# A change to a kernel

A Trainium2 kernel in raw Bass. Each change is traced through the code before it is run; then its result is given, and at the end why.

## The inputs

The reference program's inputs, by name, type and shape:

~~~text
L0_attn_x: float32 [2, 1024, 256]
L0_attn_slope_rate: float32 [16, 1, 1]
L0_attn_W_qkvu: float32 [1024, 256]
L0_attn_W_out: float32 [256, 256]
L0_ffn_wg: float32 [8, 256]
L0_ffn_sh_gate: float32 [512, 256]
L0_ffn_sh_up: float32 [512, 256]
L0_ffn_sh_down: float32 [256, 512]
L0_ffn_ex_gate: float32 [8, 512, 256]
L0_ffn_ex_up: float32 [8, 512, 256]
L0_ffn_ex_down: float32 [8, 256, 512]
L0_c: float32 [2, 256]
L0_wmod: float32 [256, 1536]
~~~

## The kernel

This version passes the check below. Parts that the changes do not touch are left out, as marked.

~~~python
import numpy as np
from contextlib import ExitStack
import concourse.bass as bass
from concourse import mybir
P = 128
B, S, D = 2, 1024, 256
KD = D // P
NH, DH = 16, 16
HP = P // DH
NT = B * S // P
NC = S // P
NE, FF, NSH = 8, 512, 8
KF = FF // P
# ... lines 14 to 17 left out
SHARED_AT = NE * SLOT + 4 * NH * P
NG = TOP * NT + NE - 1
ROW = 2 * D + 4
ACC = B * S + P
LN_EPS, RMS_EPS = 1e-5, 1e-6
GT = 4
XPOOL = 3
RT_PICKED, RT_DONE = 17, 35
def build(nc, t):
# ... lines 27 to 29 left out
    with ctx:
        def sb(name, shape, dt=f32):
            return ctx.enter_context(nc.sbuf_tensor(name, shape, dt))
        def sem(name):
            return ctx.enter_context(nc.semaphore(name))
        wx = sb("wx", [P, SHARED_AT + SLOT], bf16)
        att = wx[:, 0:NE * SLOT].bitcast(f32)
        at = [0]
        def in_att(n):
# ... lines 39 to 49 stand in the diff
        kh = [wqkvu[:, b, 0:2 * D].rearrange("p (k n) -> p k n", n=P) for b in range(2)]
        woutg = sb("woutg", [P, B, KD, D])
        kept = sb("kept", [P, KEPT])
        kept_at = dict(zip(KEPT_PARTS, np.cumsum([0, *KEPT_PARTS.values()]).tolist()))
        def keep(name):
            return kept[:, kept_at[name]:kept_at[name] + KEPT_PARTS[name]]
        ident, ones, rev, tok1, dummy = (keep(n) for n in ("ident", "ones", "rev", "tok1", "dummy"))
# ... lines 57 to 65 left out
        dk = sb("dk", [P, NH, DH])
        nsl = sb("nsl", [P, NH + KD])
# ... lines 68 to 70 left out
        mv1 = sb("mv1", [P, NT, 2])
        rs1 = sb("rs1", [P, 3, NT])
        st2 = sb("st2", [P, 2, 6])
        mv2 = sb("mv2", [P, 2, 2])
        rs2 = sb("rs2", [P, 2, 6])
        logit = sb("logit", [P, NT, NE])
        wmod = h2s[:].rearrange("p t d -> p (t d)").bitcast(f32)[:, 0:KD * 6 * D].rearrange("p (k n) -> p k n", k=KD)
        epst = sb("epst", [P, 2])
        tmp = sb("tmp", [P, 11 * 2 * D + D + ROW - 2 * D])
        used = [0]
        def carve(n, dt=f32):
            words = n if dt == f32 else n // 2
            used[0] += words
            return tmp[:, used[0] - words:used[0]] if dt == f32 else tmp[:, used[0] - words:used[0]].bitcast(dt)
        def two(n=D):
# ... lines 86 to 96 stand in the diff
        sg = [carve(FF) for _ in range(2)]
        hf = [carve(FF) for _ in range(2)]
        hs = [carve(2 * FF, bf16) for _ in range(2)]
        yb = [carve(D) for _ in range(2)]
        hsT = [carve(2 * FF, bf16) for _ in range(2)]
        score = wx[:, NE * SLOT:SHARED_AT].bitcast(f32)
        decay = score[:, 0:NH * P].rearrange("p (h n) -> p h n", h=NH)
        sd = score[:, NH * P:2 * NH * P].rearrange("p (j h n) -> p j h n", j=4, h=4)
        def stage(x, q):
            if isinstance(x, int):
                at_ = (x + 1) * SLOT + 2 * q * PIECE
                return wx[:, at_:at_ + 2 * PIECE].bitcast(f32)
            return wx[:].bitcast(f32)[:, bass.ds((x + 1) * (SLOT // 2) + q * PIECE, PIECE)]
        early_stage = qT.rearrange("p k n -> p (k n)")
        rt = wqkvu[:].rearrange("p k n -> p (k n)")
# ... lines 112 to 118 left out
        lm, ex, pr, eq, pick, m1, m2, pr2, pos = (route3() for _ in range(9))
        gbw = [rt[:, i * D:(i + 1) * D] for i in range(2)]
        mx, sm, rsm, p1, f1, p2, f2, den, rden = (route(NT) for _ in range(9))
# ... lines 122 to 129 left out
        wrow = sb("wrow", [P, B, NG])
        zer = sb("zer", [P, 2])
        dst_i = sb("dst_i", [P, NG], u32)
        ustrict = sb("ustrict", [P, P], bf16)
        onesb = sb("onesb", [P, P], bf16)
        jt = sb("jt", [1, NG])
        cbc = h2s[:].rearrange("p t d -> p (t d)").bitcast(f32)[:, KD * 6 * D:KD * (6 * D + B * P)].rearrange(
# ... lines 137 to 147 stand in the diff
        early = sd.rearrange("p j h n -> p (j h n)").rearrange("p (a b c n) -> p a b c n", a=2, b=B, c=2)
        sgn, mag = early[:, 0], early[:, 1]
        def half(bank, at, n=P):
# ... lines 151 to 157 stand in the diff
        s = {n: sem("s_" + n) for n in names}
        s_xg = [sem(f"s_xg{i}") for i in range(2)]
        s_x = [sem(f"s_xin{g}") for g in range(NT // GT)]
# ... lines 161 to 166 stand in the diff
                c, b = (c - 1, 1) if b == 0 else (c, 0)
            elif k == 2:
                c = c - 1
            if isinstance(c, int) and not (0 <= c < NC):
                return None
            return 2 * c + b, c + NC * b, b
        def steps(eng, step, ahead=None):
# ... lines 174 to 176 left out
            with eng.Fori(2, NC) as c:
# ... lines 178 to 183 left out
        def wait(eng, name, value):
            if not isinstance(value, int) or value > 0:
                eng.wait_ge(s[name] if isinstance(name, str) else name, value)
        def loop(eng, count, body):
            body(0)
            with eng.Fori(1, count) as i:
                body(i)
        def cols(tile):
            return bass.ts(tile, P)
# ... lines 193 to 195 left out
        def attention_over(e):
            e.wait_ge(s["le"], NT)
            e.wait_ge(s["lo"], NT)
            e.wait_ge(s["kvv"], KD * NT)
        def pipeline(eng, step, between=None, begin=-1):
# ... lines 201 to 205 left out
            with eng.Fori(LO, MID, 2) as f:
# ... lines 207 to 233 left out
        def _(e):
            e.dma_start(wmod[:], t["wmod"]).then_inc(s["mod"], 16)
            xin = t["x"].rearrange("(t p) d -> p t d", p=P)
            for g in range(NT // GT):
                e.dma_start(xres[:, GT * g:GT * (g + 1), :], xin[:, GT * g:GT * (g + 1), :]).then_inc(s_x[g], 16)
            e.dma_start(wqkvu[:], t["wqkvu"]).then_inc(s["w"], 16)
# ... lines 240 to 248 left out
            for j in range(0, NG, per):
                m = min(per, NG - j)
                e.dma_start(rows[:, j:j + m, :], zeros[:, 0:m * ROW // 2].rearrange("p (j d) -> p j d", j=m)).then_inc(s["fill"], 16)
                nfill += 16
            e.dma_start(t["acc"][B * S:ACC, :], zeros[:, 0:D].bitcast(f32)).then_inc(s["fill"], 16)
            e.wait_ge(s["fill"], nfill + 16)
            def step(c, b):
                me = late(c, b, 0)
                if me is None:
                    return
                n, tile, _ = me
                if isinstance(c, int) and n == 0:
                    e.wait_ge(s["qe"], 2 * KD * NT // GT)
                    e.wait_ge(s["z0"], 2)
                wait(e, "sg", 4 * n - 4)
                for h in range(HP):
                    rows = slice(h * DH, (h + 1) * DH)
                    e.dma_start(qbd[b][rows, :, h, :], qT[rows, :, cols(tile)]).then_inc(s_qb[b], 16)
# ... lines 267 to 272 left out
            def load_rows(g, p, routed):
                if routed:
# ... lines 275 to 279 left out
                    e.dma_start(xg[p].bitcast(u32).unsqueeze(1),
                                t["xg"].rearrange("(j p) d -> p j d", p=P)[:, bass.ds(row, 1), :]).then_inc(s_xg[p], 16)
                else:
                    if isinstance(g, int) and g < 2:
                        e.wait_ge(s["lo"], g + 1)
                        e.wait_ge(s["tp"], NT)
                    wait(e, "xe", g - 1)
                    e.dma_start(xg[p][:, 0:2 * D].unsqueeze(1), h2s[:, bass.ds(place(g, p), 1), 0:2 * D]).then_inc(s_xg[p], 16)
            def store_shared(g, p):
                wait(e, "ye", g + 1)
                e.dma_start(t["acc"][0:B * S, :].rearrange("(t p) d -> p t d", p=P)[:, bass.ds(place(g, p), 1), :],
# ... lines 291 to 293 left out
            e.wait_ge(s["kh"], NT)
            e.wait_ge(s["qd"], NT)
            e.wait_ge(s["y"], NT)
            e.wait_ge(s["sg"], 4 * NT)
            load_expert(0)
            load_expert(1)
            e.wait_ge(s["lo"], NT)
# ... lines 301 to 311 left out
            for g, done in ((0, None), (1, None), (2, 4), (3, 3), (4, 2), (5, 1)):
                load_rows(NT + g, g % 2, True)
                if done:
                    store_shared(NT - done, done % 2)
            end = NF - (NF - NT) % 2
            with e.Fori(NT + 6, end, 2) as g:
# ... lines 318 to 320 left out
                load_rows(g, g % 2, True)
            e.wait_ge(s["acc"], 16 * NG)
            for i in range(2):
                half_rows = slice(i * S, (i + 1) * S)
                e.dma_start(t["out"][half_rows, :], t["acc"][half_rows, :]).then_inc(s["out"], 16)
            e.wait_ge(s["out"], 32)
        @block.gpsimd
# ... lines 328 to 335 stand in the diff
                at_ = SHARED_AT
                e.tensor_tensor(wx[:, at_ + weights(q, 1):at_ + weights(q, 1) + PIECE],
                                early_stage[:, q * PIECE:(q + 1) * PIECE],
# ... lines 339 to 359 stand in the diff
                    e.tensor_tensor(xn2[:, p], xn2[:, p], modr[:, p, 2], ALU.mult).then_inc(s["ha"], 1)
                    wait(e, "ha", n + 1)
                    wait(e, "tb", n - 1)
                    wait(e, "hi", n - 1)
                    e.tensor_tensor(h2[:, p], xn2[:, p], modr[:, p, 1], ALU.add).then_inc(s["h2"], 1)
                    wait(e, "hi", n + 1)
                    wait(e, "h2", n + 1)
                    e.tensor_tensor(h2s[:, bass.ds(tile, 1), D:2 * D], h2[:, p:p + 1, :],
                                    h2s[:, bass.ds(tile, 1), 0:D], ALU.subtract).then_inc(s["lo"], 1)
# ... lines 369 to 371 left out
            def split_low(x):
# ... lines 373 to 376 left out
                e.tensor_tensor(wx[:, at_ + weights(q, 1):at_ + weights(q, 1) + PIECE], stage(x, q),
                                wx[:, at_ + weights(q, 0):at_ + weights(q, 0) + PIECE], ALU.subtract).then_inc(s["cvp"], 1)
            def dispatch(which, tiles):
                for n in tiles:
                    e.indirect_dma_start(t["xg"], bass.IndirectOffsetOnAxis(ap=(idx1, idx2)[which][:, n:n + 1], axis=0),
# ... lines 382 to 387 left out
            e.tensor_copy(h2s[:, :, 2 * D:ROW].bitcast(f32), pool_w2).then_inc(s["mt2"], 1)
# ... lines 389 to 392 left out
            for g in range(NG):
# ... lines 394 to 397 left out
                e.indirect_dma_start(t["acc"], bass.IndirectOffsetOnAxis(ap=dst_i[:, g:g + 1], axis=0),
                                     yb[g % 2], None, compute_op=ALU.add).then_inc(s["acc"], 16)
        @block.scalar
        def _(e):
# ... lines 402 to 406 left out
            e.activation(cs[:], cT[:], ACT.Silu).then_inc(s["a0"], 1)
            e.wait_ge(s["v0"], 6)
            e.wait_ge(s["v1"], 2)
            for h in range(NH):
                e.activation(decay[:, h, :], lag[:, :], ACT.Exp, scale=nsl[:, h:h + 1]).then_inc(s["a1"], 1)
            for k in range(KD):
                e.activation(dq[:, k, :], posn[:, 0:P], ACT.Exp, scale=nsl[:, NH + k:NH + k + 1])
# ... lines 414 to 426 stand in the diff
                    g = i + NT // GT // B * b
                    e.wait_ge(s["tp"], GT * (B * i + b) + GT)
                    for k in range(KD):
                        ins = e.activation(hT[:, k, bass.ts(g, GT * P)], ps[:, 6 * b + k, :], ACT.Identity,
                                           scale=modc[:, 1, k, b:b + 1], bias=modc[:, 0, k, b:b + 1])
                    ins.then_inc(s["he"], 1)
            e.wait_ge(s["wl"], NPIECE)
            with e.Fori(0, NT // GT // B) as i:
# ... lines 435 to 468 stand in the diff
                    e.activation(h2s[:, bass.ds(tile, 1), 0:D], h2[:, p:p + 1, :], ACT.Copy).then_inc(s["hi"], 1)
                if (me := late(c, b, 1)) is not None:
                    n, tile, p = me
                    wait(e, "mv2", n + 1)
                    e.activation(rs2[:, p, 2:3], mv2[:, p, 1:2], ACT.Sqrt, bias=epst[:, 0:1]).then_inc(s["sd2"], 1)
                if (me := late(c, b, 2)) is not None:
                    n, tile, p = me
                    wait(e, "tb", n + 1)
                    wait(e, "lg", n - 1)
# ... lines 478 to 483 stand in the diff
                e.activation(wx[:, bass.ds(x * SLOT + weights(q, 0), PIECE)], stage(x, q), ACT.Copy).then_inc(s["cva"], 1)
            def step(f, p, routed=None):
                if (y := tile_at(f, 2, p, routed)) and y[2]:
                    g, q, _ = y
                    wait(e, "ht", g - NT + 1)
                    if not isinstance(g, int) or g >= NT + 2:
                        wait(e, "yd", g - 1)
                    e.activation(hsT[q], ps[:, 5, :].bitcast(bf16), ACT.Copy).then_inc(s["he2"], 1)
                if (y := tile_at(f, 2, p, routed)) and y[2]:
                    g, q, _ = y
                    wait(e, "meta0", g - NT + 1)
                    if not isinstance(g, int) or g >= NT + 2:
                        wait(e, "ye", g - 1)
                    e.activation(gbw[q].unsqueeze(1), modr[:, 0, 3:4, :], ACT.Copy,
                                 scale=wrow[:, 0, bass.ds(g - NT, 1)]).then_inc(s["gw"], 1)
                if (y := tile_at(f, 0, p, routed)):
                    g, q, _ = y
# ... lines 501 to 503 left out
                    e.activation(sg[q], ps[:, 1 + 2 * q, :], ACT.Silu).then_inc(s["sl"], 1)
                    if shared and q == 1:
                        split_high((g - 1) // 2, 2)
                    elif shared and not (isinstance(g, int) and g == 0):
# ... lines 508 to 510 left out
                    if isinstance(g, int) and g == 0:
                        e.wait_ge(s["a"], NT)
                    e.activation(hs[q][:, 0:FF], hf[q], ACT.Copy).then_inc(s["hi2"], 1)
                    if shared and q == 0 and not (isinstance(g, int) and g == 0):
# ... lines 515 to 530 left out
        def _(e):
            e.memset(epst[:, 0:1], LN_EPS).then_inc(s["v1"], 1)
            e.memset(epst[:, 1:2], RMS_EPS).then_inc(s["v1"], 1)
            e.wait_ge(s["c"], 32)
            e.tensor_copy(identb[:], ident[:]).then_inc(s["v0"], 1)
            e.tensor_copy(onesb[:], ones[:]).then_inc(s["v0"], 1)
            e.tensor_scalar(ustrict[:], lag, 1.0, None, ALU.is_ge).then_inc(s["v0"], 1)
            e.tensor_scalar(nsl[:, 0:NH], slr[:, :], -1.0, None, ALU.mult).then_inc(s["v0"], 1)
            e.tensor_scalar(nsl[:, NH:NH + KD], slc[:, :], -1.0, None, ALU.mult).then_inc(s["v0"], 1)
            e.tensor_scalar(npos[:, :], posn[:, P:P + 1], -1.0, None, ALU.mult).then_inc(s["v0"], 1)
# ... lines 541 to 543 left out
            pm = half(6, 0, 2 * KD * B).rearrange("p (a k b) -> p a k b", a=2, k=KD)
            e.tensor_copy(modc[:, 0], pm[:, 0])
            e.tensor_scalar(modc[:, 1], pm[:, 1], 1.0, None, ALU.add).then_inc(s["mc"], 1)
            for g in range(NT // GT):
                e.wait_ge(s_x[g], 16)
                for i in range(GT * g, GT * (g + 1)):
                    e.bn_stats(st1[:, i, :], xres[:, i, :]).then_inc(s["st"], 1)
            e.wait_ge(s["st"], NT)
            for i in range(NT):
                e.bn_aggr(mv1[:, i, :], st1[:, i, :]).then_inc(s["mv"], 1)
            e.wait_ge(s["sdv"], 1)
            e.reciprocal(rs1[:, 1, :], rs1[:, 0, :]).then_inc(s["rs"], 1)
            e.wait_ge(s["rs"], 1)
            e.scalar_tensor_tensor(out=rs1[:, 2, :], in0=mv1[:, :, 0], scalar=-1.0, in1=rs1[:, 1, :],
                                   op0=ALU.mult, op1=ALU.mult).then_inc(s["nm"], 1)
            e.wait_ge(s["nm"], 1)
            def normalise(i):
                for b in range(B):
# ... lines 562 to 569 stand in the diff
            for b in range(B):
                src = ps[:, 2 + 2 * b:4 + 2 * b, :].rearrange("p a (c n) -> p (a c) n", c=2)
                e.tensor_copy(modr[:, b, 1:2, :], src[:, 1:2])
                e.tensor_scalar(modr[:, b, 2:3, :], src[:, 2:3], 1.0, None, ALU.add).then_inc(s["vm"], 1)
                for j in (0, 3):
                    e.tensor_scalar(sgn[:, b, j // 3, :], src[:, j], 0.0, 2.0, ALU.is_ge, ALU.mult).then_inc(s["va"], 1)
                    e.wait_ge(s["va"], 2 * b + j // 3 + 1)
                    e.scalar_tensor_tensor(out=mag[:, b, j // 3, :], in0=sgn[:, b, j // 3, :], scalar=-1.0,
                                           in1=src[:, j], op0=ALU.add, op1=ALU.mult).then_inc(s["vb"], 1)
            e.wait_ge(s["vb"], 2 * B)
            e.tensor_scalar(mag, mag, 0.25, None, ALU.max).then_inc(s["vb"], 1)
            e.wait_ge(s["vb"], 2 * B + 1)
            for b in range(B):
                for j in (0, 3):
                    e.scalar_tensor_tensor(out=modr[:, b, j, :], in0=sgn[:, b, j // 3, :], scalar=-1.0,
                                           in1=mag[:, b, j // 3, :], op0=ALU.add, op1=ALU.mult).then_inc(s["vm"], 1)
            e.wait_ge(s["vm"], 3 * B)
            e.wait_ge(s["w"], 32)
            for b in range(B):
# ... lines 589 to 628 stand in the diff
                    wait(e, "nm2", m - 1)
                if me is not None:
# ... lines 631 to 646 stand in the diff
                        e.scalar_tensor_tensor(out=kv[:, p, k, :], in0=kv[:, p, k, :], scalar=bdec[:, k:k + 1],
                                               in1=um[:, k, :], op0=ALU.mult, op1=ALU.add).then_inc(s["kvv"], 1)
                if pr is not None:
                    wait(e, "nm2", m + 1)
                    wait(e, "h2", m - 1)
                    e.tensor_scalar(xn2[:, q:q + 1, :], xres[:, bass.ds(mt, 1), :], rs2[:, q, 3:4], rs2[:, q, 4:5],
                                    ALU.mult, ALU.add).then_inc(s["xn2"], 1)
            count = [0]
            def link(ins):
                ins.then_inc(s["rt"], 1)
# ... lines 657 to 660 left out
            def routing():
                revb = rev[:, :].unsqueeze(1).to_broadcast([P, NT, NE])
                yield link(e.tensor_reduce(mx, logit[:], AX.X, ALU.max))
                yield link(e.tensor_tensor(lm, logit[:], over(mx), ALU.subtract))
                e.wait_ge(s["rex"], 1)
                yield link(e.tensor_reduce(sm, ex, AX.X, ALU.add))
                yield link(e.reciprocal(rsm, sm))
                yield link(e.tensor_tensor(pr, ex, over(rsm), ALU.mult))
                def first_largest(probs, largest, mark, onehot):
                    yield link(e.tensor_reduce(largest, probs, AX.X, ALU.max))
                    yield link(e.tensor_tensor(eq, probs, over(largest), ALU.is_equal))
                    yield link(e.tensor_tensor(pick, eq, revb, ALU.mult))
                    yield link(e.tensor_reduce(mark, pick, AX.X, ALU.max))
                    yield link(e.tensor_tensor(onehot, revb, over(mark), ALU.is_equal))
                yield from first_largest(pr, p1, f1, m1)
                yield link(e.scalar_tensor_tensor(out=pr2, in0=m1, scalar=-2.0, in1=pr, op0=ALU.mult, op1=ALU.add))
# ... lines 677 to 679 left out
                yield link(e.reciprocal(rden, den))
                meta = h2s[:, :, 2 * D:ROW].bitcast(f32)
                e.tensor_tensor(meta[:, :, 0], p1, rden, ALU.mult)
                e.tensor_copy(meta[:, :, 1], tok1[:])
                e.tensor_tensor(pool_w2[:, :, 0], p2, rden, ALU.mult)
                yield link(e.tensor_copy(pool_w2[:, :, 1], tok1[:]))
                e.wait_ge(s["rp"], 1)
                yield link(e.tensor_scalar(tiles_i, half(5, NT * NE, NE), float(P - 1), None, ALU.add))
                yield link(e.tensor_scalar(tiles_s, tiles_i, 7, None, ALU.arith_shift_right))
                yield link(e.tensor_copy(tiles_f, tiles_s))
                yield link(e.tensor_tensor_scan(tiles_end, ones[:, 0:NE], tiles_f, 0.0, ALU.mult, ALU.add))
# ... lines 691 to 706 left out
            def split_low(x, q):
                wait(e, "cvd", NPIECE * x)
                e.wait_ge(s["cva"], NPIECE * x + q + 1)
                if q == 1:
                    wait(e, "cvp", min(x, XPOOL) if isinstance(x, int) else XPOOL)
                e.tensor_tensor(wx[:, bass.ds(x * SLOT + weights(q, 1), PIECE)], stage(x, q),
                                wx[:, bass.ds(x * SLOT + weights(q, 0), PIECE)], ALU.subtract).then_inc(
                                    s["cvd"], 2 if q == 1 and isinstance(x, int) and x < XPOOL else 1)
            def take_rows(f, p, routed):
                if (y := tile_at(f, -1, p, routed)):
                    g, q, _ = y
                    wait(e, "xt", g + 1)
                    wait(e, "u2", g - 1)
                    e.tensor_copy(xT[q].bitcast(u32), ps[:, 0, 0:D].bitcast(u32)).then_inc(s["xe"], 1)
                if (y := tile_at(f, -1, p, routed)) and y[2]:
                    g, q, _ = y
# ... lines 723 to 726 left out
                    e.tensor_scalar(zer[:, 0:1], m[:, 1:2], 0.0, dummy[:, 0:1], ALU.is_equal, ALU.mult).then_inc(s["ge"], 1)
                    e.tensor_scalar(wrow[:, 1, j], m[:, 1:2], float(S), m[:, 0:1], ALU.is_gt, ALU.mult).then_inc(s["ge"], 1)
# ... lines 729 to 732 left out
            def step(f, p, routed=None):
                if not late_rows(f):
                    take_rows(f, p, routed)
                if (y := tile_at(f, 1, p, routed)):
                    g, q, _ = y
                    wait(e, "hi2", g + 1)
                    e.tensor_tensor(hs[q][:, FF:2 * FF], hf[q], hs[q][:, 0:FF], ALU.subtract).then_inc(s["lo2"], 1)
                if (y := tile_at(f, 0, p, routed)):
                    g, q, _ = y
# ... lines 742 to 746 left out
                    e.tensor_tensor(hf[q], ps[:, 2 + 2 * q, :], sg[q], ALU.mult).then_inc(s["hh"], 1)
# ... lines 748 to 751 left out
                if (y := tile_at(f, 3, p, routed)):
                    g, q, _ = y
                    if y[2]:
                        r = g - NT
                        wait(e, "gw", r + 1)
                        e.scalar_tensor_tensor(out=gbw[q].unsqueeze(1), in0=modr[:, 1, 3:4, :], scalar=wrow[:, 1, bass.ds(r, 1)],
                                               in1=gbw[q].unsqueeze(1), op0=ALU.mult, op1=ALU.add).then_inc(s["gy"], 1)
# ... lines 759 to 764 left out
                        e.tensor_tensor(yb[q], ps[:, 6 + q, 0:D], gbw[q], ALU.mult).then_inc(s["ye"], 1)
                    else:
                        wait(e, s_st[q], 8 * (g - q))
                        wait(e, "yd", g + 1)
                        if isinstance(g, int) and g == 0:
                            e.wait_ge(s["h2"], NT)
                        e.tensor_tensor(yb[q], ps[:, 6 + q, 0:D], modr[:, q, 3, :], ALU.mult).then_inc(s["gy"], 1)
                        wait(e, "gy", g + 1)
                        e.tensor_tensor(yb[q].unsqueeze(1), yb[q].unsqueeze(1), xres[:, bass.ds(place(g, q), 1), :],
# ... lines 774 to 776 left out
            def ahead():
                e.wait_ge(s["u"], NT)
                e.wait_ge(s["in_"], NT)
                e.wait_ge(s["kvv"], KD * NT)
# ... lines 781 to 787 left out
            def extra(f):
                for _ in range(share[f]):
# ... lines 790 to 795 left out
        def _(e):
            e.wait_ge(s["a0"], 1)
            e.wait_ge(s["mod"], 16)
            for a in range(2):
                for k in range(KD):
                    for kk in range(KD):
                        ins = e.matmul(half(6, (a * KD + k) * B, B), wmod[:, kk, (a * KD + k) * P:(a * KD + k + 1) * P],
                                       cs[:, kk, :], start=kk == 0, stop=kk == KD - 1)
            ins.then_inc(s["mr"], 1)
            e.wait_ge(s["ccb"], 1)
            for b in range(B):
                for a in range(2):
                    for kk in range(KD):
                        ins = e.matmul(ps[:, 2 + 2 * b + a, :], cbc[:, kk, b, :],
                                       wmod[:, kk, 2 * D + 512 * a:2 * D + 512 * (a + 1)], start=kk == 0, stop=kk == KD - 1)
            ins.then_inc(s["mr"], 1)
            def turn(i):
                for b in range(B):
                    for j in range(GT):
                        n = GT * (B * i + b) + j
                        e.wait_ge(s["xn"], n + 1)
# ... lines 817 to 823 stand in the diff
            loop(e, NT // GT // B, turn)
            e.wait_ge(s["w"], 32)
            e.wait_ge(s["he"], NT // GT)
            e.wait_ge(s["vm"], 3 * B)
# ... lines 828 to 847 stand in the diff
                if j == 0:
                    wait(e, s_qb[p], 16 * HP * (tile - NC * p + 1))
                k = j // 2
                e.matmul(ps[:, 2 + j % 2, :], kh[p][:, k, :],
                         qbd[p][:, k, 4 * (j % 2):4 * (j % 2) + 4, :].rearrange("p h n -> p (h n)"),
# ... lines 853 to 870 stand in the diff
                if me is not None:
                    n, tile, p = me
# ... lines 873 to 879 stand in the diff
                    for k in range(KD):
# ... lines 881 to 904 stand in the diff
                    wait(e, "le", m2)
                    for k in range(KD):
                        ins = e.transpose(half(4, k * P), h2[:, q2, k * P:(k + 1) * P], ident[:])
                    ins.then_inc(s["tb"], 1)
                if me is not None:
                    wait(e, "kd", n + 1)
                    wait(e, "umm", n)
                    for k in range(KD):
# ... lines 913 to 919 stand in the diff
                    wait(e, "hte", m2 + 1)
                    for k in range(KD):
                        ins = e.matmul(half(4, D), h2T[:, q2, k, :], wg[:, k, :], start=k == 0, stop=k == KD - 1)
                    ins.then_inc(s["lg"], 1)
            def turn_rows(g, p, routed):
                wait(e, s_xg[p], 8 * (g - p) + 16)
                wait(e, "xe", g)
                for m in range(4):
                    ins = e.transpose(ps[:, 0, 0:D].bitcast(bf16)[:, m * P:(m + 1) * P], xg[p][:, m * P:(m + 1) * P], identb[:])
                ins.then_inc(s["xt"], 1)
            def slot(g, routed):
# ... lines 931 to 937 stand in the diff
                for part, name, free in ((0, "g", "sl"), (1, "u2", "hh")):
                    wait(e, free, g - 1)
                    n = 0
                    if not routed:
                        for m in range(KF):
                            for n in range(3 * KD):
                                k, (a, w) = n // 3, PASSES[n % 3]
                                off = at_ + weights(part, w) + k * FF + m * P
                                ins = e.matmul(half(1 + 2 * p + part, m * P), wx[:, off:off + P],
                                               xT[p][:, (2 * a + k) * P:(2 * a + k + 1) * P],
                                               start=n == 0, stop=n == 3 * KD - 1)
                        ins.then_inc(s[name], 1)
                        continue
                    for k in range(KD):
                        for a, w in PASSES:
                            ins = e.matmul(ps[:, 1 + 2 * p + part, :], xT[p][:, (2 * a + k) * P:(2 * a + k + 1) * P],
                                           wx[:, bass.ds(at_ + weights(part, w) + k * FF, FF)],
                                           start=n == 0, stop=n == 3 * KD - 1)
                            n += 1
                    ins.then_inc(s[name], 1)
            def turn_inner(g, p):
                wait(e, "lo2", g + 1)
                wait(e, "he2", g - NT)
                for m in range(2 * KF):
                    ins = e.transpose(ps[:, 5, :].bitcast(bf16)[:, m * P:(m + 1) * P], hs[p][:, m * P:(m + 1) * P], identb[:])
                ins.then_inc(s["ht"], 1)
            def down(g, p, routed):
# ... lines 965 to 972 left out
                for k in range(KF):
                    for a, w in PASSES:
                        ins = e.matmul(ps[:, 6 + p, 0:D], inner[:, (KF * a + k) * P:(KF * a + k + 1) * P],
                                       wx[:, bass.ds(at_ + weights(2, w) + k * D, D)],
                                       start=n == 0, stop=n == 3 * KF - 1)
                        n += 1
                ins.then_inc(s["yd"], 1)
# ... lines 980 to 994 left out
            def rank(f):
# ... lines 996 to 1002 left out
                for k in range(NT):
                    ins = e.matmul(half(5, NT * NE, NE), onesb[:], picked[:, k * NE:(k + 1) * NE],
                                   start=False, stop=k == NT - 1, skip_group_check=True)
                ins.then_inc(s["rp"], 1)
            def ahead():
                e.wait_ge(s["vr"], 3 * NT)
                e.wait_ge(s["kd"], NT)
                e.wait_ge(s["sdm"], 4 * NT)
# ... lines 1011 to 1014 left out
            e.wait_ge(s["x1"], NT)
# ... lines 1016 to 1018 left out
def constants():
# ... lines 1020 to 1022 left out
    return dict(
# ... lines 1024 to 1027 left out
        ident=np.eye(P, dtype=f),
        ones=np.ones((P, P), f),
# ... lines 1030 to 1034 left out
def layout(i):
# ... lines 1036 to 1038 left out
    a = dict(
# ... lines 1040 to 1044 left out
        wqkvu=rows(i["L0_attn_W_qkvu"].T),
# ... lines 1046 to 1059 left out
def kernel(**inputs):
# ... lines 1061 to 1066 left out
    t["xg"] = nc.dram_tensor("dispatched", [NG * P, ROW // 2], mybir.dt.uint32).ap()
# ... lines 1068 to 1072 left out
~~~

## The check

Each version is built for the chip and then run in the instruction-level simulator with its race detector on. The run must end, and the outputs must be finite and agree with the reference within bounds. A version can fail by a data race, a semaphore race, a deadlock, NaN or inf, wrong values, a read of memory that it has not written, or a refusal by the build. The simulator fills memory that was never written with NaN and refuses most reads of bytes that still belong to an earlier tile.

## Change 1, to the kernel above

~~~diff
--- before.py
+++ after.py
@@ -39,11 +39,12 @@
             at[0] += n
             return att[:, at[0] - n:at[0]]
         qT = in_att(KD * B * S).rearrange("p (k n) -> p k n", k=KD)
-        uT = in_att(KD * B * S).rearrange("p (k n) -> p k n", k=KD)
         khT = in_att(2 * KD * B * S).rearrange("p (k n) -> p k n", k=2 * KD)
         kT, hT = khT[:, 0:KD], khT[:, KD:2 * KD]
         qbd = [in_att(KD * HP * P).rearrange("p (k h n) -> p k h n", k=KD, h=HP) for _ in range(2)]
-        vbd = [in_att(NH * P).rearrange("p (h n) -> p h n", h=NH) for _ in range(2)]
+        sp = in_att(NH * P).bitcast(bf16).rearrange("p (a j h n) -> p a j h n", a=2, j=4, h=4)
+        utok = in_att(2 * D).rearrange("p (a n) -> p a n", a=2)
+        vp = in_att(2 * D).bitcast(bf16).rearrange("p (a b n) -> p a b n", a=2, b=2)
         xres = sb("xres", [P, NT, D])
         h2s = sb("h2s", [P, NT, ROW], bf16)
         wqkvu = sb("wqkvu", [P, KD, 4 * D])
@@ -86,11 +87,11 @@
             return carve(2 * n).rearrange("p (a n) -> p a n", a=2)
         def two_t():
             return carve(2 * D).rearrange("p (a k n) -> p a k n", a=2, k=KD)
-        xn = two()
-        carve(ROW - 2 * D)
+        xn = tmp[:, 0:4 * D].rearrange("p (a n) -> p a n", a=4)
+        carve(ROW)
         kdec, vtok, qdec, kv = two(), two(), two_t(), two_t()
         um = carve(D).rearrange("p (k n) -> p k n", k=KD)
-        oT, sq, yT, xn2, h2, h2T = two_t(), two_t(), two_t(), two(), two(), two_t()
+        ytok, sq, yT, xn2, h2, h2T = two(), two(), two_t(), two(), two(), two_t()
         used[0] = 0
         xg = [carve(ROW, bf16) for _ in range(2)]
         xT = [carve(2 * D, bf16) for _ in range(2)]
@@ -137,11 +138,6 @@
             "p (k b n) -> p k b n", k=KD, b=B)
         wout = h2s[:].rearrange("p t d -> p (t d)").bitcast(f32)[:, KD * (6 * D + B * P):KD * (7 * D + B * P)].rearrange(
             "p (k n) -> p k n", k=KD)
-        def diag_ap(t_, k):
-            flat = t_.rearrange("p h n -> p (h n)")
-            n0 = k * HP * P
-            part = flat[:, n0:n0 + HP * P]
-            return bass.AP(part.tensor, part.offset, [part.ap[0], [P + DH, HP], [1, DH]])
         ps = ctx.enter_context(nc.psum_tensor("ps", [P, 8, 512], f32))
         tabs = h2T.rearrange("p a k n -> p (a k n)")
         lag, causal, posn = tabs[:, 0:P], tabs[:, P:2 * P], tabs[:, 2 * P:3 * P + 1]
@@ -151,7 +147,7 @@
             return ps[:, bank, at:at + n]
         names = ("w c0 c mod z0 z1 lz v0 a0 v1 a1 v2 p2 v3 mc mr vm va st mv sdv rs nm xn tp he "
                  "qkp kh qkr qe ue "
-                 "vp vr vb kp kd qd s sdm sg oe u umm kvv in_ sq y a r0 r x1 bs mv2 sd2 rc2 nm2 xn2 ha h h2 hi lo "
+                 "vp vr vb vl kp kd qd yt yte sh slo s sdm sg oe u umm kvv in_ sq y a r0 r x1 bs mv2 sd2 rc2 nm2 xn2 ha h h2 hi lo "
                  "tb hte lg le out cc ccb ge "
                  "cva cvd cvp fill ws wh wl rt rex rp sc1 sc2 mt2 "
                  "xt xe g u2 sl hh hi2 lo2 ht he2 yd ye acc gw gy meta0").split()
@@ -161,6 +157,7 @@
         s_st = [sem(f"s_st{i}") for i in range(2)]
         s_ld = [sem(f"s_ld{q}") for q in range(NPIECE)]
         s_qb = [sem(f"s_qb{i}") for i in range(2)]
+        PASSES = ((0, 0), (0, 1), (1, 0))
         block = ctx.enter_context(nc.Block())
         def late(c, b, k):
             if k == 1:
@@ -328,8 +325,6 @@
         def _(e):
             for b in range(2):
                 e.memset(qbd[b], 0.0).then_inc(s["z0"], 1)
-            for b in range(2):
-                e.memset(vbd[b], 0.0).then_inc(s["z1"], 1)
             e.memset(kv, 0.0).then_inc(s["z1"], 1)
             for q in range(NPIECE):
                 e.wait_ge(s["wh"], q + 1)
@@ -339,21 +334,15 @@
                                 wx[:, at_ + weights(q, 0):at_ + weights(q, 0) + PIECE], ALU.subtract).then_inc(s["wl"], 1)
             def step(c, b):
                 if (me := late(c, b, 0)) is not None:
-                    n, tile, _ = me
+                    n, tile, p = me
                     if isinstance(c, int) and n == 0:
                         e.wait_ge(s["qe"], 2 * KD * NT // GT)
-                        e.wait_ge(s["ue"], KD * NT // GT)
                         e.wait_ge(s["p2"], 1)
                     wait(e, "sg", 4 * n - 4)
                     e.tensor_copy(kh[b], khT[:, :, cols(tile)]).then_inc(s["kh"], 1)
                     e.tensor_tensor(qdec[:, b], qT[:, :, cols(tile)], dq[:, :, :], ALU.mult).then_inc(s["qd"], 1)
-                if (me := late(c, b, 1)) is not None:
-                    n, tile, p = me
-                    wait(e, "oe", n + 1)
-                    if isinstance(c, int) and n == 0:
-                        e.wait_ge(s["ue"], KD * NT // GT)
-                    wait(e, "a", n - 1)
-                    e.tensor_tensor(yT[:, p], oT[:, p], uT[:, :, cols(tile)], ALU.mult).then_inc(s["y"], 1)
+                    wait(e, "vr", 3 * n + 2)
+                    e.tensor_tensor(vp[:, p, 1], vtok[:, p, :], vp[:, p, 0], ALU.subtract).then_inc(s["vl"], 1)
                 if (me := late(c, b, 2)) is not None:
                     n, tile, p = me
                     wait(e, "xn2", n + 1)
@@ -414,13 +403,13 @@
                 e.activation(bdec[:, k:k + 1], posn[:, P - 1:P], ACT.Exp, scale=nsl[:, NH + k:NH + k + 1]).then_inc(s["a1"], 1)
             e.activation(dk[:, :, :], slr.unsqueeze(2).to_broadcast([P, NH, DH]), ACT.Exp,
                          scale=npos[:, 0:1]).then_inc(s["p2"], 1)
+            e.wait_ge(s["mv"], NT)
+            e.activation(rs1[:, 0, :], mv1[:, :, 1], ACT.Sqrt, bias=epst[:, 0:1]).then_inc(s["sdv"], 1)
             e.wait_ge(s["ws"], 16 * NPIECE)
             for q in range(NPIECE):
                 at_ = SHARED_AT
                 e.activation(wx[:, at_ + weights(q, 0):at_ + weights(q, 0) + PIECE],
                              early_stage[:, q * PIECE:(q + 1) * PIECE], ACT.Copy).then_inc(s["wh"], 1)
-            e.wait_ge(s["mv"], NT)
-            e.activation(rs1[:, 0, :], mv1[:, :, 1], ACT.Sqrt, bias=epst[:, 0:1]).then_inc(s["sdv"], 1)
             e.wait_ge(s["mc"], 1)
             with e.Fori(0, NT // GT // B) as i:
                 for b in range(B):
@@ -435,34 +424,40 @@
                 for b in range(B):
                     g = i + NT // GT // B * b
                     for j in range(2 * KD):
-                        e.wait_ge(s["qkp"], 3 * KD * (B * i + b) + j + 1)
+                        e.wait_ge(s["qkp"], 2 * KD * (B * i + b) + j + 1)
                         dst = (qT, kT)[j // KD]
                         e.activation(dst[:, j % KD, bass.ts(g, GT * P)], ps[:, j, :], ACT.Silu).then_inc(s["qe"], 1)
-            e.wait_ge(s["z1"], 3)
+            e.wait_ge(s["z1"], 1)
             def step_attention(c, b):
-                if (me := late(c, b, 1)) is not None:
-                    n, tile, p = me
-                    wait(e, "sg", 4 * n + 4)
-                    wait(e, "y", n - 1)
-                    wait(e, "sq", n - 1)
-                    e.activation(oT[:, p], half(5, 0, D).rearrange("p (k n) -> p k n", k=KD), ACT.Copy).then_inc(s["oe"], 1)
+                if (pr := late(c, b, 1)) is not None:
+                    m, _, q = pr
+                    wait(e, "y", m + 1)
+                    wait(e, "r0", m - 1)
+                    e.activation(sq[:, q], half(5, 0, D), ACT.Square, accum_out=rs2[:, q, 5:6]).then_inc(s["sq"], 1)
+                def high(me, j):
+                    if me is not None:
+                        n = me[0]
+                        wait(e, "sdm", 4 * n + j + 1)
+                        wait(e, "sg", 4 * n + j - 3)
+                        e.activation(sp[:, 0, j], sd[:, j], ACT.Copy).then_inc(s["sh"], 1)
                 if (me := late(c, b, 0)) is not None:
                     n, tile, p = me
                     wait(e, "vp", n + 1)
                     wait(e, "sg", 4 * n - 4)
-                    diag = vbd[p].rearrange("p h n -> p (h n)")[:, 0:NH * P].rearrange(
-                        "p (k r) -> p k r", k=KD)
                     e.activation(vtok[:, p, :], half(0, 0, D), ACT.Copy).then_inc(s["vr"], 1)
-                    for k in range(KD):
-                        dst = diag_ap(vbd[p], k)
-                        e.activation(dst, half(0, k * P).rearrange("p (h n) -> p h n", h=HP), ACT.Copy).then_inc(s["vr"], 1)
-                if (me := late(c, b, 1)) is not None:
-                    n, tile, p = me
-                    wait(e, "oe", n + 1)
-                    wait(e, "a", n - 1)
-                    e.activation(sq[:, p], oT[:, p], ACT.Square).then_inc(s["sq"], 1)
-                    wait(e, "a", n + 1)
-                    e.activation(rs2[:, p, 0:1], ps[:, 7, D:D + 1], ACT.Sqrt, scale=1.0 / D, bias=epst[:, 1:2]).then_inc(s["r0"], 1)
+                    e.activation(vp[:, p, 0], half(0, 0, D), ACT.Copy).then_inc(s["vr"], 1)
+                    wait(e, "y", n - 1)
+                    e.activation(utok[:, p], half(0, D, D), ACT.Copy).then_inc(s["vr"], 1)
+                me = late(c, b, 0)
+                high(me, 0)
+                if pr is not None:
+                    wait(e, "yt", m + 1)
+                    wait(e, "a", m - 1)
+                    e.activation(yT[:, q], half(7, D, D).rearrange("p (k n) -> p k n", k=KD), ACT.Copy).then_inc(s["yte"], 1)
+                    wait(e, "sq", m + 1)
+                    e.activation(rs2[:, q, 0:1], rs2[:, q, 5:6], ACT.Sqrt, scale=1.0 / D, bias=epst[:, 1:2]).then_inc(s["r0"], 1)
+                high(me, 1)
+                high(me, 2)
                 if (me := late(c, b, 2)) is not None:
                     n, tile, p = me
                     wait(e, "h2", n + 1)
@@ -478,6 +473,7 @@
                     e.activation(h2T[:, p], half(4, 0, D).rearrange("p (k n) -> p k n", k=KD), ACT.Copy).then_inc(s["hte"], 1)
                     wait(e, "lg", n + 1)
                     e.activation(logit[:, bass.ds(tile, 1), :], half(4, D, NE).unsqueeze(1), ACT.Copy).then_inc(s["le"], 1)
+                high(late(c, b, 0), 3)
             def split_high(x, q):
                 wait(e, "cvd", NPIECE * x)
                 e.wait_ge(s_ld[q], 16 * x + 16)
@@ -562,8 +558,8 @@
                     for j in range(GT):
                         n = GT * (B * i + b) + j
                         tile = GT * (i + NT // GT // B * b) + j
-                        wait(e, "tp", n - 1)
-                        e.tensor_scalar(xn[:, j % 2:j % 2 + 1, :], xres[:, bass.ds(tile, 1), :], rs1[:, 1, bass.ds(tile, 1)],
+                        wait(e, "tp", n - 3)
+                        e.tensor_scalar(xn[:, j:j + 1, :], xres[:, bass.ds(tile, 1), :], rs1[:, 1, bass.ds(tile, 1)],
                                         rs1[:, 2, bass.ds(tile, 1)], ALU.mult, ALU.add).then_inc(s["xn"], 1)
             loop(e, NT // GT // B, normalise)
             e.wait_ge(s["mr"], 2)
@@ -589,40 +585,45 @@
                 e.tensor_tensor(woutg[:, b], wout, modr[:, b, 0:1, :].to_broadcast([P, KD, D]), ALU.mult).then_inc(s["v3"], 1)
             e.wait_ge(s["a1"], NH)
             e.tensor_tensor(decay, decay, causal[:, :].unsqueeze(1).to_broadcast([P, NH, P]), ALU.mult).then_inc(s["lz"], 1)
-            with e.Fori(0, NT // GT // B) as i:
-                for b in range(B):
-                    g = i + NT // GT // B * b
-                    for k in range(KD):
-                        e.wait_ge(s["qkp"], 3 * KD * (B * i + b) + 2 * KD + k + 1)
-                        e.tensor_copy(uT[:, k, bass.ts(g, GT * P)], ps[:, 2 * KD + k, :]).then_inc(s["ue"], 1)
             e.wait_ge(s["lz"], 1)
             e.wait_ge(s["p2"], 1)
-            e.wait_ge(s["z1"], 3)
+            e.wait_ge(s["z1"], 1)
             def scores(n, j):
                 wait(e, "s", 4 * n + j + 1)
-                wait(e, "sg", 4 * n + j - 3)
+                wait(e, "slo", 4 * n + j - 3)
                 e.tensor_tensor(sd[:, j], ps[:, 2 + j % 2, :].rearrange("p (h n) -> p h n", h=4),
                                 decay[:, 4 * j:4 * j + 4, :], ALU.mult).then_inc(s["sdm"], 1)
+            def low(n, j):
+                wait(e, "sh", 4 * n + j + 1)
+                e.tensor_tensor(sp[:, 1, j], sd[:, j], sp[:, 0, j], ALU.subtract).then_inc(s["slo"], 1)
             def step_attention(c, b):
                 me, pr = late(c, b, 0), late(c, b, 1)
+                if pr is not None:
+                    m, mt, q = pr
+                    wait(e, "sg", 4 * m + 4)
+                    wait(e, "vr", 3 * m + 3)
+                    wait(e, "yt", m - 1)
+                    e.tensor_tensor(ytok[:, q], half(5, 0, D), utok[:, q], ALU.mult).then_inc(s["y"], 1)
                 if me is not None:
                     n, tile, p = me
                     wait(e, "kp", n + 1)
-                    wait(e, "sg", 4 * n - 4)
+                    wait(e, "u", n - 1)
                     e.tensor_tensor(kdec[:, p, :], half(1, 0, D), dk[:].rearrange("p h d -> p (h d)"), ALU.mult).then_inc(s["kd"], 1)
                     scores(n, 0)
                     scores(n, 1)
+                    low(n, 0)
                 if pr is not None:
-                    m, mt, q = pr
                     wait(e, "r0", m + 1)
                     e.reciprocal(rs2[:, q, 1:2], rs2[:, q, 0:1]).then_inc(s["r"], 1)
                     wait(e, "r", m + 1)
+                    wait(e, "a", m + 1)
                     e.scalar_tensor_tensor(out=xres[:, bass.ds(mt, 1), :], in0=half(7, 0, D).unsqueeze(1), scalar=rs2[:, q, 1:2],
                                            in1=xres[:, bass.ds(mt, 1), :], op0=ALU.mult, op1=ALU.add).then_inc(s["x1"], 1)
                 if pr is not None:
                     wait(e, "x1", m + 1)
                 if me is not None:
                     scores(n, 2)
+                    low(n, 1)
                 if pr is not None:
                     e.bn_stats(st2[:, q, :], xres[:, bass.ds(mt, 1), :]).then_inc(s["bs"], 1)
                     wait(e, "bs", m + 1)
@@ -631,16 +632,18 @@
                     scores(n, 3)
                 if pr is not None:
                     e.bn_aggr(mv2[:, q, :], st2[:, q, :]).then_inc(s["mv2"], 1)
-                    wait(e, "sd2", m + 1)
-                    e.reciprocal(rs2[:, q, 3:4], rs2[:, q, 2:3]).then_inc(s["rc2"], 1)
                 if me is not None:
+                    low(n, 2)
                     wait(e, "u", n + 1)
                     e.tensor_tensor(um, half(6, 0, D).rearrange("p (k n) -> p k n", k=KD), headm[:], ALU.mult).then_inc(s["umm"], 1)
                 if pr is not None:
+                    wait(e, "sd2", m + 1)
+                    e.reciprocal(rs2[:, q, 3:4], rs2[:, q, 2:3]).then_inc(s["rc2"], 1)
                     wait(e, "rc2", m + 1)
                     e.scalar_tensor_tensor(out=rs2[:, q, 4:5], in0=mv2[:, q, 0:1], scalar=-1.0, in1=rs2[:, q, 3:4],
                                            op0=ALU.mult, op1=ALU.mult).then_inc(s["nm2"], 1)
                 if me is not None:
+                    low(n, 3)
                     wait(e, "umm", n + 1)
                     wait(e, "in_", n + 1)
                     for k in range(KD):
@@ -817,7 +820,7 @@
                         if j == 0:
                             wait(e, "he", B * i + b - 1)
                         for k in range(KD):
-                            ins = e.transpose(half(6 * b + k, j * P), xn[:, j % 2, k * P:(k + 1) * P], ident[:])
+                            ins = e.transpose(half(6 * b + k, j * P), xn[:, j, k * P:(k + 1) * P], ident[:])
                         ins.then_inc(s["tp"], 1)
             e.wait_ge(s["c"], 32)
             e.wait_ge(s["mc"], 1)
@@ -828,20 +831,16 @@
             def project(i):
                 for b in range(B):
                     g = i + NT // GT // B * b
-                    for j in range(3 * KD):
+                    for j in range(2 * KD):
                         done = B * i + b
-                        if j < 2 * KD:
-                            wait(e, "qe", 2 * KD * done - 2 * KD + j + 1 if not isinstance(done, int) or done else 0)
-                        else:
-                            wait(e, "ue", KD * done - KD + (j - 2 * KD) + 1 if not isinstance(done, int) or done else 0)
-                        col = j * P if j < 2 * KD else 3 * D + (j - 2 * KD) * P
+                        if not isinstance(done, int) or done:
+                            e.wait_ge(s["qe"], 2 * KD * done - 2 * KD + j + 1)
                         for kk in range(KD):
-                            ins = e.matmul(ps[:, j, :], wqkvu[:, kk, col:col + P], hT[:, kk, bass.ts(g, GT * P)],
+                            ins = e.matmul(ps[:, j, :], wqkvu[:, kk, j * P:(j + 1) * P], hT[:, kk, bass.ts(g, GT * P)],
                                            start=kk == 0, stop=kk == KD - 1)
                         ins.then_inc(s["qkp"], 1)
             loop(e, NT // GT // B, project)
             e.wait_ge(s["qe"], 2 * KD * NT // GT)
-            e.wait_ge(s["ue"], KD * NT // GT)
             e.wait_ge(s["v3"], B)
             def qk(n, tile, p, j):
                 wait(e, "sdm", 4 * n + j - 1)
@@ -853,18 +852,19 @@
                          start=True, stop=True).then_inc(s["s"], 1)
             def inter(n, p, k):
                 if k == 0:
-                    wait(e, "oe", n)
+                    wait(e, "sq", n)
+                    wait(e, "y", n)
                     wait(e, "qd", n + 1)
                     wait(e, "kvv", KD * (n - 1))
-                ins = e.matmul(half(5, k * P), kv[:, p, k, :], qdec[:, p, k, :], start=True, stop=False)
+                ins = e.matmul(half(5, k * P), qdec[:, p, k, :], kv[:, p, k, :], start=True, stop=False, skip_group_check=True)
                 if k == 1:
                     ins.then_inc(s["in_"], 1)
             def values(n, p, j):
-                wait(e, "sdm", 4 * n + j + 1)
-                k = j // 2
-                for h in range(4):
-                    ins = e.matmul(half(5, k * P), vbd[p][:, 4 * j + h, :], sd[:, j, h, :],
-                                   start=False, stop=j % 2 == 1 and h == 3)
+                wait(e, "slo", 4 * n + j + 1)
+                for h in range(4 * j, 4 * j + 4):
+                    for i, (a, v) in enumerate(PASSES):
+                        ins = e.matmul(half(5, h * DH, DH), sp[:, a, j, h % 4, :], vp[:, p, v, h * DH:(h + 1) * DH],
+                                       start=False, stop=i == 2, skip_group_check=True)
                 ins.then_inc(s["sg"], 1)
             def step_attention(c, b):
                 me, pr, pp = late(c, b, 0), late(c, b, 1), late(c, b, 2)
@@ -873,7 +873,7 @@
                     wait(e, "vr", 3 * n)
                     wait(e, "kh", n + 1)
                     for kk in range(KD):
-                        ins = e.matmul(half(0, 0, D), kh[p][:, KD + kk, :], wqkvu[:, kk, 2 * D:3 * D],
+                        ins = e.matmul(ps[:, 0, :], kh[p][:, KD + kk, :], wqkvu[:, kk, 2 * D:4 * D],
                                        start=kk == 0, stop=kk == KD - 1)
                     ins.then_inc(s["vp"], 1)
                     wait(e, "kd", n)
@@ -881,24 +881,28 @@
                         ins = e.transpose(half(1, k * P), kh[p][:, k, :], ident[:])
                     ins.then_inc(s["kp"], 1)
                     qk(n, tile, p, 0)
-                    qk(n, tile, p, 1)
                 if pr is not None:
                     m, mt, q = pr
-                    wait(e, "sq", m + 1)
                     wait(e, "y", m + 1)
                     wait(e, "x1", m)
                     for k in range(KD):
-                        e.matmul(half(7, D), sq[:, q, k, :], ones[:], start=k == 0, stop=k == KD - 1)
+                        ins = e.transpose(half(7, D + k * P), ytok[:, q, k * P:(k + 1) * P], ident[:])
+                    ins.then_inc(s["yt"], 1)
+                if me is not None:
+                    qk(n, tile, p, 1)
+                    inter(n, p, 0)
+                    inter(n, p, 1)
+                if pr is not None:
+                    wait(e, "yte", m + 1)
                     for k in range(KD):
                         ins = e.matmul(half(7, 0, D), yT[:, q, k, :], woutg[:, q, k, :], start=k == 0, stop=k == KD - 1)
                     ins.then_inc(s["a"], 1)
                 if me is not None:
-                    inter(n, p, 0)
-                    wait(e, "vr", 3 * n + 3)
+                    qk(n, tile, p, 2)
+                    wait(e, "vl", n + 1)
                     values(n, p, 0)
-                    qk(n, tile, p, 2)
+                    qk(n, tile, p, 3)
                     values(n, p, 1)
-                    qk(n, tile, p, 3)
                 if pp is not None:
                     m2, _, q2 = pp
                     wait(e, "h2", m2 + 1)
@@ -913,7 +917,6 @@
                         ins = e.matmul(half(6, k * P), kdec[:, p, k * P:(k + 1) * P], vtok[:, p, k * P:(k + 1) * P],
                                        start=True, stop=True)
                     ins.then_inc(s["u"], 1)
-                    inter(n, p, 1)
                     values(n, p, 2)
                     values(n, p, 3)
                 if pp is not None:
@@ -931,7 +934,6 @@
                 if not routed:
                     return SHARED_AT
                 return e.value_load(slot_of[0:1, bass.ds(g - NT, 1)], min_val=0, max_val=(NE - 1) * SLOT)
-            PASSES = ((0, 0), (0, 1), (1, 0))
             def gate_up(g, p, routed):
                 at_ = slot(g, routed)
                 wait(e, "xe", g + 1)
~~~

### Trace

1. The diff, hunk by hunk.
- `in_att`: `uT`, `vbd` go; `sp` (2048 words), `utok` (512), `vp` (512) come.
- tmp: `xn` becomes 4 slots over `tmp[:, 0:4*D]`; `carve(ROW)`; `oT` becomes `ytok`; `sq` changes shape.
- `diag_ap` removed; semaphores `vl yt yte sh slo` added; `PASSES` moved up.
- GpSimd: `vbd` memsets and the `yT` product removed; `vp[:, p, 1]` added, increments `vl`.
- Scalar: the `sdv` Sqrt moved earlier; `qkp` counts 2*KD; `sq` from bank 5 with an accumulator; `high` (`sp[:, 0, j]`, `sh`); `vr` now for `vtok`, `vp`, `utok`; `yte` from bank 7; `high(..., 3)` placed last.
- Vector: `xn[:, j]`; `ue` loop removed; `low` (`sp[:, 1, j]`, `slo`); `ytok` from bank 5, increments `y`.
- Tensor: `project` over banks 0-3; `vp` fills bank 0; `inter` swaps operands; `values` makes three bf16 passes per head; `yt` transposes into bank 7; both `inter` calls now precede all `values`.

2. Space. `att` holds `NE * SLOT` bf16 elements. The old list was 4096+4096+8192+4096+4096 = 24576 words; the new one is 4096+8192+4096+2048+512+512 = 19456, so it shrinks. `sp` bitcast gives 4096 bf16 = 2·4·4·128; `vp` gives 1024 = 2·2·256. In tmp, `carve(ROW)` is 516, as 512+4 was, so `kdec` stays at 516. The carves total 516+2048+256+3072 = 5892, equal to 11·512+256+4. This closes.

3. `xn` now runs over words 0-1023 and so overlaps `kdec` (516-1027). Is `kdec` written while a transpose still reads `xn`? `kdec` is written after `wait(e, "kp", n + 1)`, and Tensor issues `kp` only after `e.wait_ge(s["he"], NT // GT)`, which Scalar raises after `tp`. Slot reuse: `wait(e, "tp", n - 3)` means tile n-4 has been transposed. It closes.

4. `vp`, `utok`, `vtok`. For tile n, Scalar waits `sg` 4n-4, so all tiles up to n-2 have finished `values`. For n=2 that is 4, tile 0 done. GpSimd's reads of tile n-2 are covered because Tensor waited `vl` before those `values`. `vr` rises by 3 per tile, and `wait(e, "vr", 3 * n + 2)` covers `vtok` and `vp[:, p, 0]`. `utok` waits `y` n-1 and is read under `vr` 3m+3. Bank 0 is refilled after `vr` 3n. GpSimd touches SBUF only. No race.

5. Banks 5 and 7. Vector reads bank 5 for `y`; Scalar reads it for `sq` after `wait(e, "y", m + 1)`; Tensor's `inter` waits both `sq` n and `y` n. In bank 7, `yt` waits `x1` m, `a` waits `yte` m+1, and `x1` waits `a` m+1. Writer and readers alternate, so the bank × quadrant collision that the Trainium skill's PSUM page describes does not arise.

6. `sd` and `sp`. `scores` waits `slo` 4n+j-3, so the previous tile's `low` of the same j has read `sd[:, j]`, and its `sh` came before that. `high` waits `sg` 4n+j-3 before rewriting `sp[:, 0, j]`. It closes.

7. Accumulation in bank 5. Both `inter` calls have `start=True`: k=0 into columns 0-127, k=1 into 128-255 of one bank. The old order put `values` 0 and 1 between them. The Trainium skill's PSUM page says a first matmul clears the written-bits of the whole 2 KiB bank over the written quadrants. So `inter` k=1 clears the bits of columns 0-127, and the first `values` matmul of heads 0-7, `start=False`, overwrites the k=0 inter term instead of adding. For c=0 the state `kv` is zero and nothing is lost; from c=1 heads 0-7 lose their inter-chunk part. This would show only in the final values, if the run ends.

8. Wait cycles, first trip: c=0, b=0, n=0, with no `pr` or `pp`. Tensor: `vp`, `kp`, `s` 1 and 2, `inter`, `s` 3, `values` 0 on `slo` 1. Vector: scores 0 and 1, then `low` 0 on `sh` 1. Scalar: `vr`, then `high` 0 to 2. Tensor's `values` 3 waits `slo` 4, `low(n, 3)` waits `sh` 4, and `high(late(c, b, 0), 3)` runs at once, since the `late(c, b, 2)` blocks are empty. The trip ends.

9. Trip c=0, b=1: n=1, m=0, `pp` None. `y` on `sg` 4, then `yt`, `yte`, `r0`, `a`, `x1` follow. `high` 2 on `sdm` 7 waits scores 2, which follows `x1`, which needs `a` 1; Tensor issues `a` before `qk(n, tile, p, 2)`. `sd2` on `mv2` 1 follows scores 3, whose `qk` waits `sdm` 6. All satisfied.

10. Trip c=1, b=0: n=2, m=1, and `late(1, 0, 2)` gives tile 0. Does moving `high` 3 to the end of Scalar's step meet Tensor's order? Scalar, in order: `wait(e, "tb", n + 1)`, the `hte` activation, `wait(e, "lg", n + 1)` with n=0 so `lg` ≥ 1, the `le` activation, and only then `high(late(c, b, 0), 3)`, which raises `sh` to 12.

11. Tensor in the same trip: `tb` of tile 0, then `u`, `values(n, p, 2)`, `values(n, p, 3)`, and only after them `wait(e, "hte", m2 + 1)` and the matmul `ins.then_inc(s["lg"], 1)`. `values(2, p, 3)` begins with `wait(e, "slo", 4 * n + j + 1)`, that is `slo` ≥ 12.

12. Vector: the twelfth `slo` comes from `low(n, 3)`, which begins with `wait(e, "sh", 4 * n + j + 1)`, that is `sh` ≥ 12. The ring is: Tensor needs `slo` 12; Vector needs `sh` 12 from Scalar; Scalar needs `lg` 1 from Tensor; Tensor's `lg` stands behind the `slo` 12 wait.

13. Could anything else raise these? The only printed `lg` increment is the matmul after `values` 3; `sh` comes only from `high`, `slo` only from `low`. Could the trip be skipped? `late` returns None only for c outside 0..NC-1; c-1=0 is inside. Before the change `values` waited `sdm`, raised by Vector with no Scalar step between, so the ring did not exist. It is new and holds on every schedule.

14. Remaining: `attention_over` waits `le` NT, which is never reached. `load_expert` waits `sg` 4·NT, likewise stuck, so no late DMA touches `sp` or `vp`. The moved `sdv` Sqrt waits only `mv`, raised from x DMAs and Vector, so the early phase closes.

15. Two faults stand: the ring `lg` → `sh` → `slo` → `lg` in the third attention step, and the lost inter term in bank 5. The ring stops the run before any output is compared and depends on no timing. The forecast is that the simulator stops with Tensor, Vector and Scalar waiting on each other.

Verdict before the run: it deadlocks (chance of passing: 3 in 100).

### Result

The version deadlocked.

~~~text
DeadlockException: Deadlock detected!
simulate(): machine quiescent with 42 timeline(s) still parked — deadlock:
  core 0 I-1187: parked on SemWait { wait: SyncWait { sync_type: semaphore, id: 169, ant_name: Some("s_lg"), wait_mode: sem_ge_imm, wait_value: Some(1), wait_reg: None }, receive_overhead_ns: 8 }
  core 0 I-1963: parked on SemWait { wait: SyncWait { sync_type: semaphore, id: 140, ant_name: Some("s_sh"), wait_mode: sem_ge_imm, wait_value: Some(12), wait_reg: None }, receive_overhead_ns: 7 }
  core 0 I-3259: parked on SemWait { wait: SyncWait { sync_type: semaphore, id: 141, ant_name: Some("s_slo"), wait_mode: sem_ge_imm, wait_value: Some(12), wait_reg: None }, receive_overhead_ns: 29 }
[cut]
~~~

## Trying a fix

Steps 10 to 12 found it: I-1187 is Scalar's `s_lg` 1 wait, I-1963 Vector's `s_sh` 12, I-3259 Tensor's `s_slo` 12. `high` 3 must precede the `lg` wait. Step 7's hidden second `start=True` in `inter` is mended too.

~~~diff
--- before.py
+++ after.py
@@ -467,4 +467,5 @@
                     wait(e, "mv2", n + 1)
                     e.activation(rs2[:, p, 2:3], mv2[:, p, 1:2], ACT.Sqrt, bias=epst[:, 0:1]).then_inc(s["sd2"], 1)
+                high(late(c, b, 0), 3)
                 if (me := late(c, b, 2)) is not None:
                     n, tile, p = me
@@ -474,5 +475,4 @@
                     wait(e, "lg", n + 1)
                     e.activation(logit[:, bass.ds(tile, 1), :], half(4, D, NE).unsqueeze(1), ACT.Copy).then_inc(s["le"], 1)
-                high(late(c, b, 0), 3)
             def split_high(x, q):
                 wait(e, "cvd", NPIECE * x)
@@ -857,5 +857,5 @@
                     wait(e, "qd", n + 1)
                     wait(e, "kvv", KD * (n - 1))
-                ins = e.matmul(half(5, k * P), qdec[:, p, k, :], kv[:, p, k, :], start=True, stop=False, skip_group_check=True)
+                ins = e.matmul(half(5, k * P), qdec[:, p, k, :], kv[:, p, k, :], start=k == 0, stop=False, skip_group_check=True)
                 if k == 1:
                     ins.then_inc(s["in_"], 1)
~~~

`high` 3 now needs only `sdm` 4n+4 and `sg` 4n, both raised without the current `lg`; Vector raises `mv2` after `scores` 3 and before `low` 2, so `sd2` cannot close a new ring. In bank 5, k=0 clears all bits, k=1 overwrites its cleared columns, and `values` adds to both. Semaphore counts and space stay unchanged. The remaining risk is a fault in the left-out lines or in the later phases, which the deadlock kept from running. Chance of passing: 85 in 100.

The patched version passed the check.

The run confirms that the patched version ends and its values agree; it was not run on a chip. The patch cures both faults, though neither hunk was tested alone. The forecast's "needs only `sdm` 4n+4 and `sg` 4n" is false: `high` 3 also stands behind Scalar's `h2` and `mv2` waits. It gives up having the `hte` copy ahead of `high` 3; a place between that copy and the `lg` wait would keep it.

## Why change 1 failed

The rule comes from the code: each engine's block runs its waits in order, so an increment placed behind a wait cannot help to satisfy it. A chip would hang too (not run): the Trainium skill's page on debugging hangs lists an unsatisfiable set of semaphore waits as a cause. Before the change, `values` waited on `sdm` from Vector, and Scalar had no `high`.

For bank 5 the rule is the PSUM page's, as in step 7. Earlier, `values` 0 and 1 had finished columns 0-127 before the second `start=True`, and nothing was added there afterwards.

The trace in hindsight. Steps 10 to 12 decided it, and they hold. Steps 8 and 9 hold as well: the first two trips have no tile two stages behind, so Scalar meets no `lg` wait there.

The result settles the question of step 13, whether the trip could be skipped.

Step 7's second fault stands on the code and on the rule for bank 5 above. The failing version stopped before any values were compared, and no run shows this fault alone.

To carry over. When a product between two engines gains a round trip through a third, write out the third engine's in-order waits for a trip with every pipeline stage active, and check that none placed before the new increment needs something the consumer issues later.
